# A change to a kernel

A Trainium2 kernel in raw Bass. Each change is traced through the code before it is run; then its result is given, and at the end why.

## The inputs

From the reference program:

~~~python
kernel_name = 'mk_perceiver_d1_seqx_r4_a92f51'
~~~

The reference program's inputs, by name, type and shape:

~~~text
x: float32 [8, 64, 256]
ctx_1024: float32 [8, 256, 256]
mask_BxS2_ik0: int32 [8, 256]
L0_xattn_q_w: float32 [256, 256]
L0_xattn_q_b: float32 [256]
L0_xattn_k_w: float32 [256, 256]
L0_xattn_k_b: float32 [256]
L0_xattn_v_w: float32 [256, 256]
L0_xattn_v_b: float32 [256]
L0_attn_Uq: float32 [8, 32, 32]
L0_attn_Vq: float32 [8, 32, 32]
L0_attn_bq: float32 [8, 32]
L0_attn_Uk: float32 [8, 32, 32]
L0_attn_Vk: float32 [8, 32, 32]
L0_attn_bk: float32 [8, 32]
L0_attn_Uv: float32 [8, 32, 32]
L0_attn_Vv: float32 [8, 32, 32]
L0_attn_bv: float32 [8, 32]
L0_ffn_rw1: float32 [256, 1024]
L0_ffn_rb1: float32 [1024]
L0_ffn_rw2: float32 [1024, 8]
L0_ffn_rb2: float32 [8]
L0_ffn_w1: float32 [8, 256, 1024]
L0_ffn_b1: float32 [8, 1024]
L0_ffn_w2: float32 [8, 1024, 256]
L0_ffn_b2: float32 [8, 256]
~~~

## The kernel

This version passes the check below. Parts that the changes do not touch are left out, as marked.

~~~python
# ... lines 1 to 4 stand in the diff
F16 = mybir.dt.float16
I32 = mybir.dt.int32
U32 = mybir.dt.uint32
U8 = mybir.dt.uint8
ALU = mybir.AluOpType
ACT = mybir.ActivationFunctionType
AX = mybir.AxisListType
P = 128
EPS = 1e-5
def perceiver_layer(nc, x, ctx_in, mask, q_w, q_b, k_w, k_b, v_w, v_b, Uq, Vq, bq, Uk, Vk, bk, Uv, Vv, bv,
                    rw1, rb1, rw2, rb2, w1, b1, w2, b2, out):
    B, SQ, D = x.shape
    SK = ctx_in.shape[1]
    XH = 16
    XD = D // XH
    H, DH, R = Uq.shape
    E, _, HID = w1.shape
    DC = D // P
    NT = B * SQ // P
    KT = B * SK // P
    HC = HID // P
    NTOK = B * SQ
    UNITS = NT * DC * 2
    TAIL = NT - 1
    EXTRA = 2 * NTOK // P - 1
    NBLK = E + EXTRA
    WSCALE = 64.0
    NCHUNK = 1 + 2 * E
    STAGE = 3
    HIGH_BY_ACT = tuple(range(7, NCHUNK))
    LOW_BY_DVE = (7, 10, 13)
    HIGH_BY_POOL = tuple(k for k in range(NCHUNK) if k not in HIGH_BY_ACT)
    LOW_BY_POOL = tuple(k for k in range(NCHUNK) if k not in LOW_BY_DVE)
    XSCALE = XD ** -0.5
    SSCALE = DH ** -0.5
    VW = XD + 1
# ... lines 41 to 46 stand in the diff
        def sb(name, shape, dt=F32):
            return es.enter_context(nc.sbuf_tensor(name, shape, dt))
        def sem(name):
            return es.enter_context(nc.semaphore(name))
        xs = sb("xs", [P, NT, D])
        xn = sb("xn", [P, NT, D])
        xnT = sb("xnT", [P, DC, NTOK])
        stats = sb("stats", [P, 3, NT, 6])
        mv = sb("mv", [P, 3, NT, 2])
        vareps = sb("vareps", [P, 3, NT])
        rstd = sb("rstd", [P, 3, NT])
        minus_half = sb("minus_half", [P, NT])
        ident = sb("ident", [P, P])
        ident16 = sb("ident16", [P, P], F16)
        before = sb("before", [P, P], F16)
        ones16 = sb("ones16", [P, P], F16)
        headmask = sb("headmask", [P, P // XD])
        blockmask = sb("blockmask", [P, P // DH])
        iota_f = sb("iota_f", [P, NBLK])
        limits = sb("limits", [P, 3])
        own_base = sb("own_base", [P, E])
        behind = sb("behind", [1, E])
        minus_one = sb("minus_one", [P, 1 + E])
        places = sb("places", [P, P])
        parity = sb("parity", [P, 2])
        qbias = sb("qbias", [P, DC])
        NB = 4 * DC + HC + E * HC
        biasT = sb("biasT", [P, NB])
        bv_all = sb("bv_all", [P, D])
        rb2_all = sb("rb2_all", [P, E])
        b2_sb = sb("b2_sb", [E, D])
        stage = sb("stage", [P, STAGE, DC * HID])
        rw2_sb = sb("rw2_sb", [P, HC, E])
# ... lines 80 to 138 left out
        qbd_hi = x3p[:, :, :, :].rearrange("p l t d -> p (l t d)").rearrange("p (c b h q) -> p c b h q", c=DC, b=B, h=2)
        qbd_lo = onehotT[:, :, :].rearrange("p a n -> p (a n)").rearrange("p (c b h q) -> p c b h q", c=DC, b=B, h=2)
# ... lines 141 to 147 left out
        queries = asb("queries", [P, PAIRS, B, 2, SQ], F16)
        prob = asb("prob", [P, 2, 2, 2 * SK])
        mask_i = prob[MASK_ROWS].rearrange("p u g k -> p (u g k)").bitcast(I32)
# ... lines 151 to 158 left out
        s_q, s_k = (queries[:, 2 * i:2 * i + 2].rearrange("p r b h q -> p (r b h q)").bitcast(F32).rearrange(
# ... lines 160 to 168 left out
        first_ring = stage[:, :, :].rearrange("p s n -> p (s n)").bitcast(F16).rearrange("p (s l n) -> p s l n", s=STAGE, l=2)
# ... lines 170 to 172 left out
        at = [0]
# ... lines 174 to 201 left out
        mask_rows = sem("mask_rows")
# ... lines 203 to 207 left out
        in_stage = [sem(f"in_stage{i}") for i in range(STAGE)]
        in_rw2 = sem("in_rw2")
        consts = sem("consts")
        bd_ready = sem("bd_ready")
        rstd_ready = sem("rstd_ready")
        var_ready = sem("var_ready")
# ... lines 214 to 217 left out
        mask_ready = sem("mask_ready")
# ... lines 219 to 224 left out
        qbd_ready = sem("qbd_ready")
        qbd_hi_ready = sem("qbd_hi_ready")
# ... lines 227 to 332 left out
        def _(sp):
            ctx_g = ctx_in.rearrange("b (k p) d -> p (b k) d", p=P)
            sp.dma_start(xs[:, :, :], x.rearrange("(t b) s d -> (b s) t d", b=2)).then_inc(in_x, 16)
            for i, w in enumerate((q_w, k_w, v_w)):
                sp.dma_start(wraw[:, i], w.rearrange("(c p) d -> p c d", p=P)).then_inc(in_w[i], 16)
            for n in range(2):
                sp.dma_start(ctx_sb[:, n], ctx_g[:, 4 * n:4 * n + 4]).then_inc(in_ctx[n], 16)
            for a, r in ((q_b, 0), (k_b, DC)):
                sp.dma_start(brow[r:r + DC, :], a.rearrange("(c p) -> c p", p=P)).then_inc(in_brow, 16)
            for a, r in ((bq, SQB), (bk, SKB)):
                sp.dma_start(brow[r:r + DC, :], a.rearrange("(c h) d -> c (h d)", c=DC)).then_inc(in_brow, 16)
            sp.dma_start(brow[RB:RB + HC, :], rb1.rearrange("(c p) -> c p", p=P)).then_inc(in_brow, 16)
            sp.dma_start(brow[EB:EB + E * HC, :], b1.rearrange("e (c p) -> (e c) p", p=P)).then_inc(in_brow, 16)
            sp.dma_start(mask_i[:, :], mask.rearrange("b k -> (b k)").partition_broadcast(32)).then_inc(in_mask, 16)
            for i, a in enumerate((Vq, Vk, Vv, Uq, Uk, Uv)):
                sp.dma_start(uv[:, i], a.rearrange("(c h) r d -> (h r) c d", c=DC)).then_inc(in_uv, 16)
            sp.dma_start(vb_all[:, :], v_b.partition_broadcast(P)).then_inc(in_vb, 16)
            sp.dma_start(bv_all[:, :], bv.rearrange("h d -> (h d)").partition_broadcast(P)).then_inc(in_misc, 16)
            sp.dma_start(rb2_all[:, :], rb2.partition_broadcast(P)).then_inc(in_misc, 16)
            sp.dma_start(b2_sb[:, :], b2).then_inc(in_misc, 16)
            sp.dma_start(rw2_sb[:, :, :], rw2.rearrange("(c p) e -> p c e", p=P)).then_inc(in_rw2, 16)
            def stack_keys(n, quarters=range(4)):
                sp.wait_ge(k_lo_out, DC * (n + 1))
                for r in quarters:
                    rows = slice(32 * r, 32 * (r + 1))
                    stack = keys_of(n).rearrange("p (c r) k -> p c r k", c=DC)[:, :, r]
                    for to, part in ((LO_ROWS, k_hi[n % RING]), (HI_ROWS, k_lo[n % RING]), (HI_ROWS_2, k_hi[n % RING])):
                        sp.dma_start(stack[to], part[rows]).then_inc(in_keys[n], 16)
            def stack_queries(part, to, half):
                for r in (2 * half, 2 * half + 1):
                    rows = slice(32 * r, 32 * (r + 1))
                    stack = queries[:, :, :, :, :].rearrange("p (c r) b h q -> p c r (b h q)", c=DC)[:, :, r]
                    sp.dma_start(stack[to], part[rows].rearrange("p c b h q -> p c (b h q)")).then_inc(in_queries[half], 16)
            def load_context(n):
                sp.wait_ge(ct_done, 2 * (n - 1))
                sp.dma_start(ctx_sb[:, n % 2], ctx_g[:, 4 * n:4 * n + 4]).then_inc(in_ctx[n], 16)
            def load_chunk(k):
                if k >= STAGE:
                    wait_low_part(sp, k - STAGE)
                if k == 0:
                    src = rw1.rearrange("(c p) h -> p c h", p=P)
                else:
# ... lines 375 to 402 stand in the diff
                sp.wait_ge(out_ready, t + 1)
                sp.dma_start(out_v[:, t], xn[:, t]).then_inc(stored, 16)
            sp.wait_ge(stored, 16 * NT)
        @block.gpsimd
        def _(pool):
            step = [0]
            def link(ins):
                step[0] += 1
                ins.then_inc(consts, 1)
                pool.wait_ge(consts, step[0])
            def norm_scale(n, t):
                pool.wait_ge(var_ready, xn_count(n, t))
                pool.tensor_tensor(rstd[:, n, t:t + 1], vareps[:, n, t:t + 1], minus_half[:, t:t + 1],
                                   ALU.pow).then_inc(rstd_ready, 1)
            link(pool.memset(ident[:, :], 0.0))
# ... lines 418 to 423 stand in the diff
                n = P // width
                link(pool.memset(m[:, :], 1.0))
                link(pool.affine_select(out=m[:, :], in_=m[:, :], compare_op=ALU.is_ge, fill=0.0,
                                        base=0, pattern=[[-width, n]], channel_multiplier=1))
                link(pool.affine_select(out=m[:, :], in_=m[:, :], compare_op=ALU.is_ge, fill=0.0,
                                        base=width - 1, pattern=[[width, n]], channel_multiplier=-1))
            link(pool.memset(v_sb[:, :, :, XD:VW], 1.0))
            link(pool.memset(s_v[:, :, :, DH:DH + 1], 1.0))
            link(pool.tensor_copy(ident16[:, :], ident[:, :]))
            link(pool.memset(ones16[:, :], 1.0))
            link(pool.affine_select(out=before[:, :], in_=ones16[:, :], compare_op=ALU.is_gt, fill=0.0,
                                    base=0, pattern=[[1, P]], channel_multiplier=-1))
            link(pool.iota(iota_f[:, :], pattern=[[1, NBLK]], base=0, channel_multiplier=0,
                           allow_small_or_imprecise_dtypes=True))
            for k in range(3):
                pool.memset(limits[:, k:k + 1], float((k + 1) * P))
            link(pool.iota(own_base[:, :], pattern=[[P, E]], base=-1, channel_multiplier=0,
                           allow_small_or_imprecise_dtypes=True))
            pool.memset(minus_one[:, :], -1.0)
            link(pool.iota(behind[:, :], pattern=[[-1, E]], base=E - 2, channel_multiplier=0,
                           allow_small_or_imprecise_dtypes=True))
            link(pool.iota(extra_base[:, :], pattern=[[P, EXTRA]], base=E * P - 1, channel_multiplier=0,
                           allow_small_or_imprecise_dtypes=True))
            link(pool.iota(places[:, :], pattern=[[1, P]], base=1, channel_multiplier=0,
                           allow_small_or_imprecise_dtypes=True))
            assert step[0] == CONSTS
            def small_context(n):
                pool.wait_ge(ct_hi_d, n + 1)
                pool.wait_ge(ct_out_a, n + 1)
                if n >= 2:
                    pool.wait_ge(v_done, 2 * (n - 1))
                pool.tensor_scalar(ctx_small[:, :, n % 2, :], ctx_hi[:, :, n % 2, :], 1 / WSCALE, 1.0,
                                   ALU.mult, ALU.mult).then_inc(ct_small, 1)
# ... lines 457 to 459 left out
            for i in range(6):
                pool.tensor_tensor(uvbd[:, i].rearrange("p c (h r) -> p c h r", r=R),
                                   uv[:, i].unsqueeze(2).broadcast_to([P, DC, P // DH, R]),
                                   blockmask[:, :].unsqueeze(1).unsqueeze(3).broadcast_to([P, DC, P // DH, R]),
                                   ALU.mult).then_inc(bd_ready, 1)
            small_context(1)
            pool.wait_ge(in_vb, 16)
            pool.wait_ge(xn_ready, NT)
            for t in range(NT):
                pool.tensor_tensor(xs[:, t, :], xs[:, t, :], vb_all[:, :], ALU.add).then_inc(vb_added, 1)
            small_context(2)
            small_context(3)
            def high(k):
                pool.wait_ge(in_stage[k % STAGE], 16 * (k // STAGE + 1))
                pool.tensor_scalar(parts(k)[0], stage[:, k % STAGE, :], WSCALE, 1.0, ALU.mult,
                                   ALU.mult).then_inc(split_hi_p, 1)
            def scale(k):
                w = stage[:, k % STAGE, :]
                wait_high_part(pool, k)
                pool.tensor_scalar(w, w, WSCALE, 1.0, ALU.mult, ALU.mult).then_inc(chunk_scaled, 1)
            def low(k):
                hi, lo = parts(k)
                pool.wait_ge(chunk_scaled, LOW_BY_POOL.index(k) + 1)
                pool.tensor_tensor(lo, stage[:, k % STAGE, :], hi, ALU.subtract).then_inc(split_lo_p, 1)
            def split(k):
                if k in HIGH_BY_POOL:
                    high(k)
                scale(k)
                low(k)
            def add_value_bias(t):
                pool.wait_ge(xn_ready, xn_count(1, t))
                pool.wait_ge(in_misc, 48)
                pool.tensor_tensor(xs[:, t, :], xs[:, t, :], bv_all[:, :], ALU.add).then_inc(bv_added, 1)
# ... lines 493 to 517 stand in the diff
            for t in range(NT):
                norm_scale(2, t)
                pool.wait_ge(xn_ready, xn_count(2, t))
                if t == TAIL:
                    split(6)
                pool.wait_ge(x3p_hi, t + 1)
                pool.tensor_tensor(x3p[:, 1, t, :], xn[:, t, :], x3p[:, 0, t, :], ALU.subtract).then_inc(x3p_lo, 1)
            wait_low_part(pool, 7)
            for k in range(8, NCHUNK):
                if k in LOW_BY_POOL:
                    split(k)
            def copy_first(b):
                expert = pool.value_load(owner[0:1, b - E:b - E + 1], min_val=0, max_val=E - 1)
                if b - E >= STAGE:
                    pool.wait_ge(h_done, 2 * (b - STAGE + 1))
                for l in range(2):
                    pool.tensor_copy(first_ring[:, (b - E) % STAGE, l, :],
                                     weights(bass.ds(expert, 1), l, 0, DC * HID)).then_inc(first_copied, 1)
            for k in LOW_BY_DVE:
                wait_low_part(pool, k)
            for k in LOW_BY_POOL:
                wait_low_part(pool, k)
            pool.wait_ge(owner_ready, 1)
            extras = pool.value_load(owner[0:1, EXTRA:], min_val=0, max_val=EXTRA)
            for b in range(E, NBLK):
                with pool.If(extras > b - E):
                    copy_first(b)
        @block.tensor
        def _(pe):
            pe.wait_ge(consts, 2)
            for i in range(3):
                pe.wait_ge(in_w[i], 16)
                for dc in range(DC):
                    for oc in range(DC):
# ... lines 552 to 592 left out
            pe.wait_ge(in_brow, 96)
            pe.transpose(ps[:, 3, 0:NB], brow[:, :], ident[0:NB, 0:NB]).then_inc(wt_done, 1)
            pe.wait_ge(xt_out, 2)
            for oc in range(DC):
                for dc in range(DC):
                    m = pe.matmul(ps[:, 6 + oc, :], wT[:, dc, oc * P:(oc + 1) * P], xnT[:, dc, :],
                                  start=(dc == 0), stop=(dc == DC - 1))
                m.then_inc(q_done, 1)
            def scores(u):
                t, c, pp = u // 4, u // 2 % 2, u % 2
                if u == 0:
                    pe.wait_ge(in_queries[0], 96)
                    pe.wait_ge(mask_rows, 1)
                    pe.wait_ge(ct_out_d, 4)
                    pe.wait_ge(ct_out_a, 4)
                elif u == 1:
                    pe.wait_ge(in_queries[1], 96)
                    pe.wait_ge(k_lo_out, 4 * DC)
                else:
                    pe.wait_ge(exp_ready, 2 * (u - 2) + 2)
                pe.wait_ge(in_keys[t], 208)
                for i in range(2):
                    pair = 4 * c + 2 * pp + i
                    for j in range(2):
                        m = pe.matmul(ps[:, 2 * (u % 2) + i, j * SK:(j + 1) * SK], queries[:, pair, 2 * t + j, :, :],
                                      keys_of(t)[:, pair, j * SK:(j + 1) * SK], start=True, stop=True)
                m.then_inc(sc_done, 1)
            for n in range(4):
                if n + 1 < 4:
                    turn_context(n + 1)
                pe.wait_ge(ct_out_d, n + 1)
                pe.wait_ge(ct_out_a, n + 1)
                pe.wait_ge(ct_small, n + 1)
# ... lines 626 to 633 stand in the diff
                        pe.wait_ge(k_lo_out, DC * (n - 1) + oc + 1)
                    i = 0
                    for dc in range(DC):
                        for wl, c_part in part_pairs:
                            m = pe.matmul(ps[:, 2 + oc, :], wkv[:, wl, 0, dc, oc * P:(oc + 1) * P],
# ... lines 639 to 644 stand in the diff
                    for i in range(2):
                        k = 0
                        for dc in range(DC):
                            for wl, c_part in part_pairs:
                                m = pe.matmul(ps[:, 4 + j, i * D:(i + 1) * D],
                                              c_part[:, dc, n % 2, (2 * j + i) * P:(2 * j + i + 1) * P],
                                              wkv[:, wl, 1, dc, :], start=(k == 0), stop=(k == 3 * DC - 1))
                                k += 1
                    m.then_inc(v_done, 1)
                if n == 1:
                    turn_u()
            def turn_probs(u):
                for i in range(2):
                    pe.wait_ge(exp_ready, 2 * u + i + 1)
                    if u:
                        pe.wait_ge((pt_out_a, pt_out_d)[i], u)
                    else:
                        pe.wait_ge(v_out, 8)
                    for k in range(4):
                        kt, j = divmod(k, 2)
                        m = pe.transpose(ps[:, 4 + i, k * P:(k + 1) * P],
                                         prob[:, u % 2, i, j * SK + kt * P:j * SK + (kt + 1) * P], ident[:, :])
                    m.then_inc(pt_done, 1)
            def times_values(u):
                t, c, pp = u // 4, u // 2 % 2, u % 2
                if u == 0:
                    pe.wait_ge(m_out, 1)
                if u % 4 == 0 and t >= 2:
                    pe.wait_ge(x1_ready, t - 1)
                for i in range(2):
                    pe.wait_ge((pt_out_a, pt_out_d)[i], u + 1)
                    for h2 in range(2):
                        head = 8 * c + 2 * (2 * pp + i) + h2
# ... lines 678 to 751 left out
            scores(1)
            for u in range(UNITS):
                if u + 2 < UNITS:
                    scores(u + 2)
# ... lines 756 to 809 left out
            for half in range(2):
                for i in range(4):
                    m = router_products(ps[:, (3, 5)[half], i * P:(i + 1) * P], 4 * half + i, slice(TAIL * P, NTOK))
# ... lines 813 to 873 left out
            def first_weights(b, l, start):
                if b >= E:
                    return first_ring[:, (b - E) % STAGE, l, start:start + P]
                return weights(expert(b), l, start, P)
            def hidden_chunk(b, hc):
                half, i = divmod(hc, 4)
# ... lines 880 to 885 left out
                if i == 0 and b:
                    pe.wait_ge(h_lo, 2 * (b - 1) + half + 1)
                n = 0
                for dc in range(DC):
                    for wl, xl in ((1, 0), (0, 1), (0, 0)):
                        m = pe.matmul(ps[:, 2 + half, i * P:(i + 1) * P],
# ... lines 892 to 978 left out
                    combine(b - 1)
                    close(b + 1)
            with pe.If(extras > 0):
                chain(E - 1)
            with pe.Else():
                close(E - 1)
        @block.scalar
        def _(act):
            for i in range(2):
                act.wait_ge(wt_done, i + 2)
                act.copy(wkv[:, 0, i], ps[:, i + 1, :].rearrange("p (c n) -> p c n", c=DC)).then_inc(wkv_hi_out, 1)
            for i in range(2):
                act.wait_ge(xt_done, i + 1)
                act.copy(xnT[:, :, 2 * i * P:(2 * i + 2) * P], ps[:, 4 + i, :].rearrange("p (c n) -> p c n", c=DC)).then_inc(xt_out, 1)
            def split(k):
                act.wait_ge(in_stage[k % STAGE], 16 * (k // STAGE + 1))
                act.mul(parts(k)[0], stage[:, k % STAGE, :], WSCALE).then_inc(split_hi, 1)
            def turned_context(n):
                act.wait_ge(ct_done, 2 * n + 2)
                if n >= 2:
                    act.wait_ge(v_done, 2 * (n - 1))
                act.copy(ctx_hi[:, :, n % 2, 2 * P:4 * P], ps[:, 1, :].rearrange("p (c n) -> p c n", c=DC)).then_inc(ct_out_a, 1)
            def exps(u):
                act.wait_ge(max_ready, u + 1)
                if u >= 2:
                    act.wait_ge(pt_done, 2 * (u - 2) + 2)
                for i in range(2):
                    for j in range(2):
                        m = act.activation(prob[:, u % 2, i, j * SK:(j + 1) * SK],
                                           ps[:, 2 * (u % 2) + i, j * SK:(j + 1) * SK],
                                           ACT.Exp, bias=nmax[:, u, 2 * i + j:2 * i + j + 1])
                    m.then_inc(exp_ready, 1)
            turned_context(0)
# ... lines 1012 to 1019 stand in the diff
                    if n >= RING:
# ... lines 1021 to 1026 stand in the diff
                        act.wait_ge(consts, 10)
                    t = 4 * n + 2 * j
                    act.copy(v_sb[:, t:t + 2, :, 0:XD],
                             ps[:, 4 + j, :].rearrange("p (t h d) -> p t h d", t=2, d=XD)).then_inc(v_out, 1)
                if n == 0:
                    for oc in range(DC):
                        act.wait_ge(q_done, oc + 1)
                        act.wait_ge(qbias_ready, 1)
                        act.activation(qh[:, oc, :], ps[:, 6 + oc, :], ACT.Identity,
                                       bias=qbias[:, oc:oc + 1]).then_inc(qhi_out, 1)
                if n == 1:
                    act.wait_ge(qhi_out, DC)
                    act.wait_ge(parity_ready, 1)
                    for h2 in range(2):
                        m = act.mul(qbd_hi[:, :, :, h2, :], qh[:, :, :].rearrange("p c (b q) -> p c b q", b=B),
                                    parity[:, h2:h2 + 1])
                    m.then_inc(qbd_hi_ready, 1)
                if n == 1:
                    act.wait_ge(ut_done, 1)
                    act.copy(uT[:, 0:2], ps[:, 6, :].rearrange("p (i c n) -> p i c n", i=2, c=DC))
                    act.copy(uT[:, 2], ps[:, 7, 0:DC * P].rearrange("p (c n) -> p c n", c=DC)).then_inc(ut_out, 1)
            def probs_turned(u):
                if u >= 2:
                    act.wait_ge(pv_done, u - 1)
                act.wait_ge(pt_done, 2 * u + 1)
                act.copy(pT[:, u % 2, 0], ps[:, 4, :].rearrange("p (k q) -> p k q", k=4)).then_inc(pt_out_a, 1)
            def x1_turned(t):
                act.wait_ge(x2t_done, t + 1)
                act.copy(s_xT[:, t], ps[:, 2 * t, 0:D].rearrange("p (c n) -> p c n", c=DC)).then_inc(x2t_out, 1)
            def queries_keys_values(t):
                act.wait_ge(sq_done, t + 1)
                for dst, first, at in ((s_q, SQB, 0), (s_k, SKB, D)):
                    for c in range(DC):
                        m = act.activation(dst[:, t, c, :], ps[:, 2 * t + 1, at + c * P:at + (c + 1) * P], ACT.Identity,
# ... lines 1061 to 1064 left out
            def self_exp(t):
                act.wait_ge(ssub_ready, t + 1)
                act.activation(s_sc[:, t], s_sc[:, t], ACT.Exp, scale=SSCALE).then_inc(sexp_ready, 1)
# ... lines 1068 to 1075 left out
            for u in range(UNITS):
                if u + 1 < UNITS:
                    exps(u + 1)
# ... lines 1079 to 1099 left out
            def router_silu(hc):
                act.wait_ge(r1_done, hc + 1)
                piece = ps[:, router_bank(hc), 0:TAIL * P]
                act.activation(piece, piece, ACT.Silu,
                               bias=biasT[:, RB + hc:RB + hc + 1], scale=1 / WSCALE).then_inc(r1_act, 1)
# ... lines 1105 to 1109 left out
            for half in range(2):
                act.wait_ge(r1_done, HC + half + 1)
                for i in range(4):
                    hc = 4 * half + i
                    piece = ps[:, (3, 5)[half], i * P:(i + 1) * P]
                    m = act.activation(piece, piece, ACT.Silu, bias=biasT[:, RB + hc:RB + hc + 1], scale=1 / WSCALE)
                m.then_inc(r1_act, 1)
            split(7)
            act.wait_ge(gap_ready, 1)
            act.activation(th[:, :], gap[:, :], ACT.Tanh, scale=0.5).then_inc(th_ready, 1)
            split(8)
# ... lines 1121 to 1125 left out
            def hidden(b):
                if b >= E:
                    expert = act.value_load(owner[0:1, b - E:b - E + 1], min_val=0, max_val=E - 1)
                for half in range(2):
                    act.wait_ge(h_done, 2 * b + half + 1)
                    for i in range(4):
                        biases = biasT[:, EB:EB + E * HC].rearrange("p (e c) -> p e c", c=HC)[:, :, 4 * half + i]
                        bias = biases[:, b:b + 1] if b < E else biases[:, bass.ds(expert, 1)]
                        piece = ps[:, 2 + half, i * P:(i + 1) * P]
                        m = act.activation(piece, piece, ACT.Silu, bias=bias, scale=1 / WSCALE)
# ... lines 1136 to 1144 left out
            split(9)
            hidden(0)
            for b in range(E - 1):
# ... lines 1148 to 1153 left out
                if b == 0:
                    split(10)
                if b == 2:
                    split(13)
                if b == 4:
                    split(16)
                output(b)
                if b == 0:
                    split(11)
                if b == 1:
                    split(12)
                if b == 2:
                    split(14)
                if b == 3:
                    split(15)
            def chain(b):
                if b + 2 < NBLK:
                    with act.If(extras > b + 2 - E):
                        gathered(b + 2)
                        hidden(b + 1)
                        output(b)
                        chain(b + 1)
                    with act.Else():
                        hidden(b + 1)
                        output(b)
                        output(b + 1, X_BANK)
                else:
                    hidden(b + 1)
                    output(b)
                    output(b + 1, X_BANK)
            with act.If(extras > 0):
                chain(E - 1)
            with act.Else():
                output(E - 1, X_BANK)
        @block.vector
        def _(dve):
            step = [0]
            def link(ins):
                step[0] += 1
                ins.then_inc(dve_step, 1)
                dve.wait_ge(dve_step, step[0])
            def norm_stats(n, t):
                link(dve.bn_stats(stats[:, n, t, :], xs[:, t, :]))
                link(dve.bn_aggr(mv[:, n, t, :], stats[:, n, t, :]))
                dve.tensor_scalar(vareps[:, n, t:t + 1], mv[:, n, t, 1:2], EPS, None, ALU.add).then_inc(var_ready, 1)
            def norm_apply(n, t):
# ... lines 1200 to 1206 stand in the diff
            for t in range(NT):
                norm_apply(0, t)
            dve.wait_ge(wt_done, 1)
            dve.tensor_scalar(wT[:, :, :], ps[:, 0, :].rearrange("p (c n) -> p c n", c=DC), XSCALE, None,
                              ALU.mult).then_inc(wt_out, 1)
            for i in range(2):
                dve.wait_ge(wkv_hi_out, i + 1)
                dve.tensor_tensor(wkv_rest[:, i], ps[:, i + 1, :].rearrange("p (c n) -> p c n", c=DC), wkv[:, 0, i],
                                  ALU.subtract).then_inc(wt_out, 1)
            dve.wait_ge(wt_out, 3)
            dve.tensor_scalar(wkv[:, 1], wkv_rest[:, :, :, :], WSCALE, None, ALU.mult).then_inc(wkv_ready, 1)
            def turned_context(n):
                dve.wait_ge(ct_done, 2 * n + 1)
                if n >= 2:
                    dve.wait_ge(v_done, 2 * (n - 1))
                dve.tensor_copy(ctx_hi[:, :, n % 2, 0:2 * P], ps[:, 0, :].rearrange("p (c n) -> p c n", c=DC)).then_inc(ct_hi_d, 1)
                for j, done in ((0, ct_hi_d), (1, ct_out_a)):
                    dve.wait_ge(done, n + 1)
                    cols = slice(2 * j * P, 2 * (j + 1) * P)
                    m = dve.tensor_tensor(ctx_lo[:, :, n % 2, cols], ps[:, j, :].rearrange("p (c n) -> p c n", c=DC),
                                          ctx_hi[:, :, n % 2, cols], ALU.subtract)
                m.then_inc(ct_out_d, 1)
            turned_context(0)
            dve.wait_ge(wt_done, 4)
            dve.tensor_scalar(qbias[:, :], ps[:, 3, QB:QB + DC], XSCALE, None, ALU.mult).then_inc(qbias_ready, 1)
            dve.tensor_copy(biasT[:, :], ps[:, 3, 0:NB]).then_inc(wt_out, 1)
            dve.wait_ge(in_mask, 16)
            dve.tensor_scalar(mask16[MASK_ROWS, :], mask_i[:, :], 0.0, F16_MAX, ALU.is_gt, ALU.mult).then_inc(mask_ready, 1)
            dve.wait_ge(consts, 6)
            dve.tensor_reduce(parity[:, :], headmask[:, :].rearrange("p (a h) -> p h a", h=2), AX.X,
                              ALU.add).then_inc(parity_ready, 1)
            def split(k):
                wait_high_part(dve, k)
                hi, lo = parts(k)
                dve.scalar_tensor_tensor(out=lo, in0=stage[:, k % STAGE, :], scalar=WSCALE, in1=hi,
                                         op0=ALU.mult, op1=ALU.subtract).then_inc(split_lo_d, 1)
            def maxima(u):
                dve.wait_ge(sc_done, u + 1)
                r = 2 * (u % 2)
                dve.tensor_reduce(nmax[:, u, :].rearrange("p (i j) -> p i j", i=2),
                                  ps[:, r:r + 2, :].rearrange("p i (j k) -> p i j k", j=2),
                                  AX.X, ALU.max, negate=True).then_inc(max_ready, 1)
# ... lines 1249 to 1256 stand in the diff
                        dve.wait_ge(in_keys[n - RING], 208)
                    dve.scalar_tensor_tensor(out=k_lo[n % RING][:, oc, :], in0=ps[:, 2 + oc, :],
# ... lines 1259 to 1264 stand in the diff
                        dve.wait_ge(qhi_out, oc + 1)
                        dve.scalar_tensor_tensor(out=ql[:, oc, :], in0=ps[:, 6 + oc, :], scalar=qbias[:, oc:oc + 1],
                                                 in1=qh[:, oc, :], op0=ALU.add, op1=ALU.subtract).then_inc(q_out, 1)
                if n == 1:
                    dve.wait_ge(q_out, DC)
                    dve.wait_ge(parity_ready, 1)
                    for h2 in range(2):
                        m = dve.tensor_scalar(qbd_lo[:, :, :, h2, :], ql[:, :, :].rearrange("p c (b q) -> p c b q", b=B),
                                              parity[:, h2:h2 + 1], None, ALU.mult)
                    m.then_inc(qbd_ready, 1)
            def probs_turned(u):
                if u >= 2:
                    dve.wait_ge(pv_done, u - 1)
                dve.wait_ge(pt_done, 2 * u + 2)
                dve.tensor_copy(pT[:, u % 2, 1], ps[:, 5, :].rearrange("p (k q) -> p k q", k=4)).then_inc(pt_out_d, 1)
            def add_heads(o, recip, width, n, t, ready):
                link(dve.reciprocal(recip, o[:, :, width]))
                link(dve.tensor_tensor(o[:, :, 0:width], o[:, :, 0:width],
                                       recip.unsqueeze(2).broadcast_to([P, D // width, width]), ALU.mult))
                stream = xs[:, t, :].rearrange("p (h d) -> p h d", d=width)
                dve.tensor_tensor(stream, o[:, :, 0:width], stream, ALU.add).then_inc(ready, 1)
                dve.wait_ge(ready, t + 1)
                norm_stats(n, t)
            def add_cross(t):
                dve.wait_ge(pv_done, 4 * (t + 1))
                dve.wait_ge(vb_added, NT)
                add_heads(ps[:, 6 + t % 2, 0:XH * VW].rearrange("p (h d) -> p h d", d=VW), orec[:, t, :], XD, 1, t,
                          x1_ready)
            def self_centre(t):
                dve.wait_ge(ssc_done, t + 1)
                s = ps[:, 2 * t:2 * t + 2, 0:D].rearrange("p b (k q) -> p b k q", q=SQ)
                link(dve.tensor_reduce(s_max[:, t, :].rearrange("p (b k) -> p b k", b=2), s, AX.X, ALU.max))
                dve.tensor_tensor(s_sc[:, t].rearrange("p (b k) q -> p b k q", b=2), s,
# ... lines 1298 to 1314 left out
            maxima(1)
            for u in range(UNITS):
                if u + 2 < UNITS:
                    maxima(u + 2)
# ... lines 1319 to 1358 left out
            for half in range(2):
                dve.wait_ge(r1_act, HC + half + 1)
                hcs = slice(4 * half, 4 * half + 4)
                src = ps[:, (3, 5)[half], :].rearrange("p (c n) -> p c n", c=4)
                dve.tensor_copy(rh[:, 0, hcs, TAIL * P:], src).then_inc(r1_hi, 1)
                dve.wait_ge(r1_hi, HC + half + 1)
# ... lines 1365 to 1440 left out
            def hidden(b):
                for half in range(2):
                    dve.wait_ge(h_act, 2 * b + half + 1)
                    if b >= 2:
                        dve.wait_ge(y_done, b - 1)
                    src = ps[:, 2 + half, :].rearrange("p (c n) -> p c n", c=4)
                    dve.tensor_copy(hp[:, b % 2, 0, 4 * half:4 * half + 4, :], src).then_inc(h_hi, 1)
                    dve.wait_ge(h_hi, 2 * b + half + 1)
                    dve.tensor_tensor(hp[:, b % 2, 1, 4 * half:4 * half + 4, :], src,
                                      hp[:, b % 2, 0, 4 * half:4 * half + 4, :], ALU.subtract).then_inc(h_lo, 1)
# ... lines 1451 to 1473 left out
            split(7)
# ... lines 1475 to 1478 left out
            for b in range(E - 1):
# ... lines 1480 to 1488 left out
                if b == 0:
                    split(10)
                if b == 1:
                    owners()
                if b == 2:
                    split(13)
# ... lines 1495 to 1527 left out
def kernel(**inputs):
    import numpy as _np
    import concourse.bacc as _bacc
    from concourse import mybir as _mybir
    from concourse.bass_utils import run_bass_kernel_spmd as _run
# ... lines 1533 to 1542 left out
~~~

## The check

Each version is built for the chip and then run in the instruction-level simulator with its race detector on. The run must end, and the outputs must be finite and agree with the reference within bounds. A version can fail by a data race, a semaphore race, a deadlock, NaN or inf, wrong values, a read of memory that it has not written, or a refusal by the build. The simulator fills memory that was never written with NaN and refuses most reads of bytes that still belong to an earlier tile. The race detector takes semaphore waits and drains, with what follows from them, as order. Queue order serves between TensorE's matmuls and transposes, except in the row-tile case below; on another engine it does not order a compute instruction's write after an earlier compute instruction's read, whatever the distance. It also counts as data races, when nothing orders them, two engines on one PSUM bank and 32-partition quadrant, reads included; two matmuls from different row tiles of one tiling mode into one bank and quadrant; and two Pool instructions in which different Q7 cores both read or both write the same 16 partitions, the cores being counted from each operand's start partition. A wait on an engine's compute instruction covers its earlier compute instructions. Most reads of SBUF or PSUM bytes last written under another tensor's name are refused, padding included.

## Change 1, to the kernel above

~~~diff
--- before.py
+++ after.py
@@ -1,4 +1,5 @@
 from contextlib import ExitStack, nullcontext
+from struct import pack, unpack
 import concourse.bass as bass
 from concourse import mybir
 F32 = mybir.dt.float32
@@ -41,6 +42,7 @@
     PAIRS = XH // 2
     LO_ROWS, HI_ROWS, HI_ROWS_2, MASK_ROWS = (slice(32 * i, 32 * (i + 1)) for i in range(4))
     F16_MAX = 65504.0
+    TWICE_MINUS_MAX = unpack("<f", pack("<HH", 0xFBFF, 0xFBFF))[0]
     Y_BANK, X_BANK = 4, 5
     es = ExitStack()
     with es:
@@ -375,28 +377,28 @@
                     src = (w1, w2)[(k - 1) % 2][(k - 1) // 2].rearrange("(c p) h -> p c h", p=P)
                 sp.dma_start(stage[:, k % STAGE, :].rearrange("p (c h) -> p c h", c=src.shape[1]),
                              src).then_inc(in_stage[k % STAGE], 16)
-            load_context(2)
-            sp.wait_ge(mask_ready, 1)
-            for t in range(NT):
+            def spread_mask(t):
+                sp.wait_ge(mask_ready, 1)
                 sp.dma_start(keys_of(t)[MASK_ROWS], mask16[MASK_ROWS, 2 * t * SK:2 * (t + 1) * SK].unsqueeze(1).broadcast_to(
                     [32, PAIRS, 2 * SK])).then_inc(in_keys[t], 16)
+            load_context(2)
+            spread_mask(0)
             for k in range(STAGE):
                 load_chunk(k)
-            stack_keys(0, (0, 1))
+            stack_keys(0, (0,))
             load_context(3)
-            stack_keys(0, (2, 3))
-            sp.wait_ge(qbd_ready, 1)
-            stack_queries(qbd_lo, LO_ROWS, 0)
-            sp.wait_ge(qbd_hi_ready, 1)
-            stack_queries(qbd_hi, HI_ROWS, 0)
-            stack_queries(qbd_hi, HI_ROWS_2, 0)
-            stack_keys(1)
-            stack_queries(qbd_lo, LO_ROWS, 1)
-            stack_queries(qbd_hi, HI_ROWS, 1)
-            stack_queries(qbd_hi, HI_ROWS_2, 1)
-            stack_keys(2)
-            stack_keys(3)
-            for k in range(STAGE, NCHUNK):
+            stack_keys(0, (1, 2, 3))
+            for half in range(2):
+                sp.wait_ge(qbd_ready, 1)
+                stack_queries(qbd_lo, LO_ROWS, half)
+                sp.wait_ge(qbd_hi_ready, 1)
+                stack_queries(qbd_hi, HI_ROWS, half)
+                stack_queries(qbd_hi, HI_ROWS_2, half)
+            for n in range(1, 4):
+                stack_keys(n)
+                spread_mask(n)
+                load_chunk(STAGE + n - 1)
+            for k in range(STAGE + 3, NCHUNK):
                 load_chunk(k)
             out_v = out.rearrange("(t b) s d -> (b s) t d", b=2)
             for t in range(NT):
@@ -418,6 +420,8 @@
             link(pool.affine_select(out=ident[:, :], in_=ident[:, :], compare_op=ALU.not_equal, fill=1.0,
                                     base=0, pattern=[[-1, P]], channel_multiplier=1))
             link(pool.memset(minus_half[:, :], -0.5))
+            pool.memset(queries[MASK_ROWS].rearrange("p r b h q -> p (r b h q)").bitcast(F32), TWICE_MINUS_MAX).then_inc(mask_rows, 1)
+            pool.wait_ge(mask_rows, 1)
             for t in range(NT):
                 norm_scale(0, t)
             for m, width in ((headmask, XD), (blockmask, DH)):
@@ -493,25 +497,25 @@
             split(0)
             pool.wait_ge(v_done, 2 * 4)
             split(1)
-            split(2)
+            high(2)
+            scale(2)
+            norm_scale(1, 0)
+            low(2)
+            add_value_bias(0)
             pool.wait_ge(m_done, 1)
-            high(3)
-            norm_scale(1, 0)
-            add_value_bias(0)
-            scale(3)
-            low(3)
+            split(3)
+            norm_scale(1, 1)
             pool.wait_ge(qbd_ready, 1)
             pool.wait_ge(qbd_hi_ready, 1)
             high(4)
+            add_value_bias(1)
             scale(4)
-            norm_scale(1, 1)
-            add_value_bias(1)
             low(4)
+            norm_scale(1, 2)
             pool.wait_ge(sc_done, 4)
             high(5)
+            add_value_bias(2)
             scale(5)
-            norm_scale(1, 2)
-            add_value_bias(2)
             low(5)
             norm_scale(1, 3)
             add_value_bias(3)
@@ -626,8 +630,6 @@
                 if n == 0:
                     pe.wait_ge(wkv_ready, 1)
                     pe.wait_ge(wt_out, 4)
-                if n == 3:
-                    scores(0)
                 part_pairs = ((0, ctx_lo), (1, ctx_small), (0, ctx_hi))
                 for oc in range(DC):
                     if n:
@@ -639,6 +641,8 @@
                                           c_part[:, dc, n % 2, :], start=(i == 0), stop=(i == 3 * DC - 1))
                             i += 1
                     m.then_inc(k_done, 1)
+                if n == 3:
+                    scores(0)
                 for j in range(2):
                     if n:
                         pe.wait_ge(v_out, 2 * (n - 1) + j + 1)
@@ -1012,8 +1016,6 @@
             for n in range(4):
                 if n + 1 < 4:
                     turned_context(n + 1)
-                if n == 3:
-                    exps(0)
                 for oc in range(DC):
                     act.wait_ge(k_done, DC * n + oc + 1)
                     act.wait_ge(wt_out, 4)
@@ -1021,6 +1023,8 @@
                         act.wait_ge(in_keys[n - RING], 208)
                     act.activation(k_hi[n % RING][:, oc, :], ps[:, 2 + oc, :], ACT.Identity,
                                    bias=biasT[:, KB + oc:KB + oc + 1]).then_inc(k_hi_out, 1)
+                if n == 3:
+                    exps(0)
                 for j in range(2):
                     act.wait_ge(v_done, 2 * n + j + 1)
                     if n == 0:
@@ -1200,7 +1204,6 @@
                 dve.wait_ge(rstd_ready, xn_count(n, t))
                 dve.tensor_scalar(xn[:, t, :], xs[:, t, :], mv[:, n, t, 0:1], rstd[:, n, t:t + 1],
                                   ALU.subtract, ALU.mult).then_inc(xn_ready, 1)
-            dve.memset(queries[MASK_ROWS].rearrange("p r b h q -> p (r b h q)"), -F16_MAX).then_inc(mask_rows, 1)
             dve.wait_ge(in_x, 16)
             for t in range(NT):
                 norm_stats(0, t)
@@ -1249,8 +1252,6 @@
             for n in range(4):
                 if n + 1 < 4:
                     turned_context(n + 1)
-                if n == 3:
-                    maxima(0)
                 for oc in range(DC):
                     dve.wait_ge(k_hi_out, DC * n + oc + 1)
                     if n >= RING:
@@ -1259,6 +1260,8 @@
                                              scalar=biasT[:, KB + oc:KB + oc + 1],
                                              in1=k_hi[n % RING][:, oc, :],
                                              op0=ALU.add, op1=ALU.subtract).then_inc(k_lo_out, 1)
+                if n == 3:
+                    maxima(0)
                 if n == 0:
                     dve.wait_ge(qbias_ready, 1)
                     for oc in range(DC):
~~~

### Trace

1. Hunks in order.
 - Import of `pack, unpack`; constant `TWICE_MINUS_MAX`.
 - SP: `spread_mask(t)` replaces the loop over all t. stays as it is; key and query stacking is reordered, and chunks 3, 4, 5 are loaded behind key stacks 1, 2, 3 (`in_keys`, `in_queries`, `in_stage`, `mask16`).
 - Pool: memset of `queries[MASK_ROWS]` as F32, raising `mask_rows`, then a wait on it.
 - Pool: chunk splits 2 to 5 interleave differently with `norm_scale(1, t)` and `add_value_bias(t)`.
 - PE, ACT, DVE: `scores(0)`, `exps(0)`, `maxima(0)` move behind the K work of n = 3 (PSUM banks 0 and 1).
 - DVE: its memset of the mask rows is removed.

2. Value of the memset. 0xFBFF is fp16 -65504, which is `-F16_MAX`. The pair 0xFBFFFBFF as fp32 has exponent field 0xF7, so it is finite, about -2.7e36, and `unpack` yields it exactly as a Python float. Both halves of each word therefore hold -65504. The free size `PAIRS*B*2*SQ` is even, so the fp32 view is whole. `mask_i` bitcasts a row slice in the same form and `s_q` bitcasts `queries` to F32; the bytes keep the name `queries`. Pool writes SBUF here, which is legal.

3. Does moving that memset lose an order? Its reader is PE, through `pe.wait_ge(mask_rows, 1)` in `scores(0)`. The query DMAs write the other three row groups only. With the operand starting at partition 96, the race detector counts Q7 cores from that start, so a later Pool instruction could be served by other cores; `pool.wait_ge(mask_rows, 1)` directly after closes this. It is not a `link`, so `step[0] == CONSTS` and waits such as `consts, 10` are unmoved. The deleted DVE line carried no wait.

4. SP counts. `in_keys[t]` gets 4 quarters × 3 DMAs plus one mask spread: 13 × 16 = 208, as waited. For t = 0 the quarters are (0,) and (1, 2, 3), each once. `in_queries[half]` gets 2 × 3 DMAs = 96. Chunks: 0 to 2, then 3, 4, 5 for n = 1, 2, 3, then from 6; none is skipped or repeated.

5. Is `mask16` overwritten before the late spreads for t = 1 to 3 read it? Its storage is left out. The spread's only completion signal is `in_keys[t]`, and the printed waits on it ask for the full 208, both before and after. Any overwriter ordered behind the spread by these waits is still ordered behind it, because 208 cannot be reached without the spread. The source itself is guarded by `sp.wait_ge(mask_ready, 1)` at each call.

6. Half 1 of the queries is now stacked before `stack_keys(1)`, so before its wait `k_lo_out >= 4`. The sources need `qbd_ready` and `qbd_hi_ready`. DVE raises `qbd_ready` in n = 1 behind both k_lo instructions of that trip, so a wait on it covers `k_lo_out` 4 as well. Nothing is lost there.

7. Can SP block on `load_chunk(3)` before `stack_keys(2)`? It needs the low part of chunk 0. Pool reaches `split(0)` after `small_context(3)`: `ct_hi_d` 4, `ct_out_a` 4, `v_done` 4. Those come from the top of trip n = 2 (`turned_context(3)`) and from V of n = 0 and 1. Context 3 is loaded earlier on SP, behind `ct_done` 4. None of it needs keys 2, so it proceeds.

8. `load_chunk(4)` before `stack_keys(3)`: the low part of chunk 1 sits behind `v_done` 8, which is V of n = 3. PE must first run K of n = 3 (`k_lo_out` 5 and 6) and `scores(0)`. `scores(0)` needs `in_queries[0]` 96, `mask_rows`, contexts at 4 and `in_keys[0]` 208; the SP DMAs behind these are all issued earlier. V of n = 3 then waits `v_out` 5 and 6, from n = 2. K of n = 3 on ACT waits `in_keys[n - RING]`; `RING` is left out, but since n = 3 the index is at most 2 for any ring of one or more, and keys 0 to 2 with their masks are issued before `load_chunk(4)`. No cycle.

9. `load_chunk(5)` needs `low(2)`, now behind `norm_scale(1, 0)`. That needs `add_cross(0)`: `pv_done` 4, so units 0 to 3, with PE also issuing scores up to unit 6. Those want keys 0 and 1. All four key stacks and masks are issued before `load_chunk(5)`, so SP holds nothing they need. `add_cross` also wants `vb_added` NT, raised by Pool before `small_context(2)`. Chunk 5 itself is first wanted by `high(5)`, after `low(2)`.

10. The Pool order further on: does the sequence of scale and bias change? It remains `norm_scale(1,0)`, bias 0, scale 1, bias 1, scale 2, bias 2, scale 3, bias 3, so counts of `rstd_ready` and `bv_added` mean the same. `split_hi_p` runs 2, 3, 4, 5; `low(2)` waits `chunk_scaled` 3, already raised by `scale(2)`. The guards remain ahead of their writes: `v_done` 8 before chunk 1, `m_done` before `high(3)`, both qbd waits before `high(4)`, `sc_done` 4 before `high(5)`. `norm_scale(1,2)` now precedes the `sc_done` wait, but add_cross(2) already implies unit 3's scores. The parts of the DVE loop between are left out.

11. Scores moved across K. Does PE wait on a reader that is itself stuck? PE: K(3), `scores(0)`, V(3). ACT: K copies, `exps(0)`, V copies. DVE: k_lo, `maxima(0)`. `maxima(0)` needs `sc_done` 1, available after K(3) and without any ACT V copy. `exps(0)` follows `max_ready` 1. PE's V(3) does not wait on `exps(0)`. The three chains share one order, so no circle forms.

12. PSUM: `scores(0)` writes banks 0 and 1 after `ct_out_d` 4 and `ct_out_a` 4, which cover the last readers of the turned context. K uses 2 and 3, V uses 4 and 5. The Trainium skill's PSUM page makes two engines on one bank and quadrant a collision; here DVE's maxima follow `sc_done` and ACT's exps follow `max_ready`. `scores(1)` into banks 2 and 3 still waits `k_lo_out` 4·DC, which follows the ACT reads through `k_hi_out`.

13. `exps(0)` overwrites `prob`, where `mask_i` lay. DVE's mask conversion precedes `maxima(0)` on DVE, and `max_ready` covers it.

14. Weighing: no cycle, lost count or unguarded byte appears in the printed lines. The riskiest new access is the late read of `mask16` by `spread_mask(3)`; the 208 waits on `in_keys` close it. The remaining doubt lies in storage and loop lines left out. The forecast is a pass.

Verdict before the run: it passes the check (chance of passing: 83 in 100).

### Result

The version passed the check.

## Why change 1 passed

A near version failed with a data race:

~~~text
RaceCondition: Serialization hazard (Pool instruction with Q7 core 0 writing SBUF partitions 96-111 then Pool instruction with Q7 core 6 writing SBUF partitions 96-111): the earlier instruction is Pool instruction #9 and engine Pool is only synchronized with Pool instructions through #8 when the current instruction issues; two Q7 cores both reading, or both writing, the same 16 SBUF partitions at the same time can corrupt data and hang the Pool engine (seen on trn2 hardware). Make the Pool engine wait for the earlier instruction's completion before it issues the current one.
Earlier instruction:
[cut]
~~~

From that version to this one:

~~~diff
--- before.py
+++ after.py
@@ -422,4 +422,5 @@
             link(pool.memset(minus_half[:, :], -0.5))
             pool.memset(queries[MASK_ROWS].rearrange("p r b h q -> p (r b h q)").bitcast(F32), TWICE_MINUS_MAX).then_inc(mask_rows, 1)
+            pool.wait_ge(mask_rows, 1)
             for t in range(NT):
                 norm_scale(0, t)
~~~

The weak point was the memset of `queries[MASK_ROWS]` that moved from DVE to Pool. Its operand starts at partition 96, and in a Pool compute instruction the Q7 cores are counted from the operand's start, so core 0 writes partitions 96-111. The first `norm_scale(0, t)` after it writes `rstd[:, n, t:t + 1]` on all 128 partitions, where core 6 writes 96-111. `norm_scale` waits only for `var_ready`, which DVE raises and which says nothing of the memset.

`pool.wait_ge(mask_rows, 1)` holds Pool until the memset has finished. The near version differs in that line alone. Its message names core 0 and then core 6, both writing partitions 96-111, with the earlier instruction, #9, not waited for. Its instruction listing is cut, but the one line that cures it waits for the memset, so the memset is the earlier instruction; the later one is likely the first `norm_scale`. The rule comes from the check's text and the message; the Trainium skill's GPSIMD page agrees that consecutive Pool instructions are no barrier between the cores.

The other moved work holds on the printed waits: `in_keys[t]` still needs 13 × 16 = 208 and each half of the queries 6 × 16 = 96.

On a chip. No chip run of this version is shown, and a pass in the simulator leaves that open.

The trace in hindsight. The forecast was right. Step 3 decided it: it named the operand's start at partition 96, the cores counted from there, and the wait that closes it; the near version's failure confirms this. Recounted: 208, 96, `k_lo_out` 4 for `stack_keys(1)`, `chunk_scaled` 3 for `low(2)`. Step 14 ranked "the late read of `mask16`" as riskiest, while the near run shows that the Pool memset was one line from failing. Step 5 rested on the unprinted storage of `mask16` and step 10 on left-out loop lines; the pass settles these doubts for the check. Step 8 did not need the unprinted `RING`, since its argument holds for any ring of one or more.

To carry over. When a memset or other compute instruction whose operand starts at a partition above 0 moves to Pool, count the Q7 cores from that start and compare them with the next Pool instructions on the same 16 partitions. Look for a Pool wait on the moved instruction's own completion; a wait on another engine's unrelated semaphore does not cover it.
